# A change to a kernel

A Trainium2 kernel in Tile for eight cores. Each change is traced through the code before it is run; then its result is given, and at the end why.

## The inputs

From the reference program:

~~~python
kernel_name = 'mk_conv_preact_d1_conv_nchw32_7370de'
_drawn_inputs = setup_float32
def setup_float32(seed: int = 0):
    np.random.seed(seed)
    _w = jnp.asarray
    def _rec_inputs():
        import jax
        import jax.numpy as jnp
        _gk = jax.random.key(0)
        x = 1.508e-05 + 1 * jax.random.normal(jax.random.fold_in(_gk, 1), (8, 32, 512, 512), jnp.float32)
        return x
    x = _rec_inputs()
    def _L0_conv_setup():
        import jax, jax.numpy as jnp
        import numpy as np
        LEVELS = 3
        def _wavelet_pyramid(x, levels=LEVELS):
            B, C, H, W = x.shape
            k1 = jnp.array([0.25, 0.5, 0.25], dtype=x.dtype)
            K = jnp.outer(k1, k1)[None, None]
            result = x
            for level in range(levels):
                sh, sw = (H // 2 ** level, W // 2 ** level)
                if min(sh, sw) <= 2:
                    break
                temp = result[:, :, :sh, :sw].reshape(B * C, 1, sh, sw)
                approx = jax.lax.conv_general_dilated(temp, K, window_strides=(1, 1), padding='SAME', dimension_numbers=('NCHW', 'OIHW', 'NCHW'))
                down = approx[:, :, ::2, ::2][:, :, :sh // 2, :sw // 2]
                result = result.at[:, :, :sh // 2, :sw // 2].set(down.reshape(B, C, sh // 2, sw // 2))
            return result
        key = jax.random.key(0)
        x = jax.random.normal(key, (8, 32, 512, 512), dtype=jnp.float32)
        return {'x': x}
    _L0_conv_all = _L0_conv_setup()
    _L0_conv_in = {k: v for k, v in _L0_conv_all.items() if k in ()}
    del _L0_conv_all
    return {
        "x": x,
    }
def setup_float32(seed=0):
    import zlib
    import numpy as np
    out = dict(_drawn_inputs(seed))
    spreads = {}
    factors = {}
    for name, (base, spread) in spreads.items():
        noise = np.random.default_rng([zlib.crc32(name.encode()), seed]).standard_normal(out[name].shape)
        drawn = base * np.exp(spread * noise) if base else spread * noise
        out[name] = jnp.asarray(drawn.astype(out[name].dtype))
    for name, factor in factors.items():
        out[name] = (out[name] * factor).astype(out[name].dtype)
    return out
def setup_inputs():
    return {k: jnp.asarray(v).astype(jnp.bfloat16) for k, v in setup_float32(0).items()}
~~~

## The kernel

This version passes the check below.

~~~python
import numpy as np
from concourse import mybir
import concourse.bass as bass
from concourse.replica_groups import get_cc_xor_peer_info
GROUPS = [list(range(8))]
K = 2
XB = 3
PF = 2
N0 = 3
T = 20
HEAD = 3
COUNT = {1: 20, 4: 20, 5: 20, 2: 17, 3: 16, 6: 16, 7: 16}
ORDER = [1, 4, 5, 2, 3, 6, 7]
EPS = 1e-5
BF, F32 = mybir.dt.bfloat16, mybir.dt.float32
ALU = mybir.AluOpType
ACT = mybir.ActivationFunctionType
def plan():
    g = 0
    steps = []
    for t in range(T):
        row = {}
        if t < N0:
            row[0] = g
            g += 1
        for j in ORDER:
            n, tt, m = COUNT[j] - HEAD, t - HEAD, T - HEAD
            if t < HEAD or ((tt + 1) * n) // m > (tt * n) // m:
                row[j] = g
                g += 1
        steps.append(row)
    assert g == 128, g
    return steps
def input_shard_spec():
    return {}
def low(mask, n):
    out = 0
    while n:
        b = mask & -mask
        out |= b
        mask ^= b
        n -= 1
    return out
def weight_table():
    def sel(off, limit, w):
        m = np.zeros((128, 128), np.float32)
        for c in (0, 64):
            for p in range(limit):
                src = 2 * p + off
                if src >= 0:
                    m[c + src, c + p] = w
        return m
    def keep(limit):
        m = np.zeros((128, 128), np.float32)
        for c in (0, 64):
            for p in range(limit, 64):
                m[c + p, c + p] = 1.0
        return m
    mats, at = [], {}
    def add(key, m):
        at[key] = len(mats)
        mats.append(m)
    add(("keep", 0), keep(32))
    for off in (-1, 0, 1):
        for d in (0, 1):
            if not (off == -1 and d == 0):
                add((0, off, d, 0), sel(off, 32, 0.125 if d == 0 else 0.0625))
    for lev, lim in ((1, 16), (2, 8)):
        add(("keep", lev), keep(lim))
        by = {}
        for off in (-1, 0, 1):
            for d in (0, 1):
                for e in (0, 1):
                    if off == -1 and d == 0:
                        continue
                    w = (0.5 if d == 0 else 0.25) * (0.5 if e == 0 else 0.25)
                    if (off, w) not in by:
                        by[off, w] = len(mats)
                        mats.append(sel(off, lim, w))
                    at[lev, off, d, e] = by[off, w]
    return np.concatenate(mats, axis=1), at
def taps(rows):
    lo, n = rows.start, len(rows)
    off = 0 if lo < 4 else 1
    out = [(lo, n, (2 * lo) % 8, off, 0), (lo, n, (2 * lo + 1) % 8, off, 1)]
    if lo % 4 == 0:
        out.append((lo, 1, 7, off - 1, 1))
        lo, n = lo + 1, n - 1
    if n:
        out.append((lo, n, (2 * lo - 1) % 8, off, 1))
    return out
def kernel(tc, ins, outs):
    nc = tc.nc
    x, out = ins["x"], outs[0]
    xg = x[:].flatten().rearrange("(g p f) -> g p f", g=128, p=128)
    og = out[:].flatten().rearrange("(g p f) -> g p f", g=128, p=128)
    steps = plan()
    P, SP = mybir.EngineType.Pool, mybir.EngineType.SP
    wnp, at = weight_table()
    NW = wnp.shape[1] // 128
    wdram = nc.inline_tensor(wnp.astype(mybir.dt.np(BF)) if hasattr(mybir.dt, "np") else wnp.astype(__import__("ml_dtypes").bfloat16), name="wtab")
    rowc = np.ones((128, 1), np.float32)
    rowc[0] = rowc[64] = 0.75
    cdram = nc.inline_tensor(rowc, name="rowc")
    with tc.tile_pool(name="fix", bufs=1) as fix, tc.tile_pool(name="wk", bufs=2) as wk, \
            tc.tile_pool(name="ps", bufs=1, space=bass.MemoryType.PSUM) as ps, \
            tc.tile_pool(name="ps2", bufs=2, space=bass.MemoryType.PSUM) as ps2:
        xb = [fix.tile([128, 4096], BF, name=f"xb{i}") for i in range(XB)]
        slots = {(j, k): fix.tile([128, 4096], BF, name=f"slot{j}_{k}") for j in ORDER for k in range(K)}
        W = fix.tile([128, NW * 128], BF, name="W")
        rowt = fix.tile([128, 1], F32, name="rowt")
        onesA = fix.tile([128, 128], F32, name="onesA")
        onesB = fix.tile([128, 128], F32, name="onesB")
        dn0s = [fix.tile([128, 8, 258], BF, name=f"dn0_{i}") for i in range(2)]
        dn1s = [fix.tile([128, 8, 130], BF, name=f"dn1_{i}") for i in range(2)]
        nc.vector.memset(onesA[:], 1.0 / 256)
        epst = fix.tile([128, 1], F32, name="epst")
        nc.vector.memset(epst[:], EPS)
        nc.vector.memset(onesB[:], 1.0 / (256 * 2048))
        for d in dn0s + dn1s:
            nc.vector.memset(d[:, :, 0:2], 0.0)
        def wt(key):
            i = at[key]
            return W[:, i * 128:(i + 1) * 128]
        def loads(rank, t):
            if t < T and rank in steps[t]:
                nc.sync.dma_start(out=xb[t % XB][:], in_=xg[steps[t][rank]])
        for arm in tc.SwitchCoreId([SP], n=128):
            for t in range(PF):
                loads(arm.logical % 8, t)
        nc.scalar.dma_start(out=rowt[:], in_=cdram[:])
        nc.scalar.dma_start(out=W[:], in_=wdram[:])
        def compute(t):
            xf = xb[t % XB]
            x3 = xf[:].rearrange("p (s w) -> p s w", s=8)
            dn0, dn1 = dn0s[t % 2], dn1s[t % 2]
            st = wk.tile([128, 4], F32, name="st")
            junk = wk.tile([128, 2048], BF, name="junk", bufs=1)
            nc.scalar.activation(junk[:], xf[:, 0:2048], ACT.Identity, accum_out=st[:, 2:3])
            nc.scalar.activation(junk[:], xf[:, 0:2048], ACT.Square, accum_out=st[:, 3:4])
            bs = wk.tile([128, 4, 6], F32, name="bs")
            for c in range(4):
                nc.vector.bn_stats(bs[:, c, :], xf[:, 2048 + c * 512:2560 + c * 512])
            nc.vector.bn_aggr(st[:, 0:2], bs[:].rearrange("p a b -> p (a b)"))
            nc.vector.scalar_tensor_tensor(st[:, 1:2], st[:, 0:1], st[:, 0:1], st[:, 1:2], ALU.mult, ALU.add)
            sp = ps.tile([128, 2], F32, name="sp")
            nc.tensor.matmul(sp[:], onesA[:], st[:, 0:2], start=True, stop=False)
            nc.tensor.matmul(sp[:], onesB[:], st[:, 2:4], start=False, stop=True)
            h = wk.tile([128, 8, 256], BF, name="h")
            tt = wk.tile([128, 8, 256], BF, name="tt", bufs=1)
            u0 = wk.tile([128, 8, 1], F32, name="u0")
            nc.vector.tensor_tensor(tt[:, :, 1:256], x3[:, :, 1:510:2], x3[:, :, 3:512:2], ALU.add)
            nc.vector.scalar_tensor_tensor(h[:, :, 1:256], x3[:, :, 2:512:2], 2.0, tt[:, :, 1:256], ALU.mult, ALU.add)
            nc.vector.scalar_tensor_tensor(u0[:], x3[:, :, 0:1], 2.0, x3[:, :, 1:2], ALU.mult, ALU.add)
            mv = wk.tile([128, 2], F32, name="mv")
            q = wk.tile([128, 6], F32, name="q")
            nc.vector.tensor_copy(mv[:], sp[:])
            M = mv[:, 0:1]
            nc.vector.tensor_scalar(h[:, :, 0:1], u0[:], M, None, ALU.add)
            nc.vector.scalar_tensor_tensor(q[:, 0:1], M, M, mv[:, 1:2], ALU.mult, ALU.subtract)
            nc.vector.tensor_scalar(q[:, 1:2], q[:, 0:1], -1.0, 0.0, ALU.mult, ALU.max)
            R, B, A, B0 = q[:, 2:3], q[:, 3:4], q[:, 4:5], q[:, 5:6]
            nc.scalar.activation(q[:, 0:1], q[:, 1:2], ACT.Sqrt, bias=epst[:])
            nc.vector.reciprocal(R, q[:, 0:1])
            nc.vector.tensor_scalar(B, M, R, -1.0, ALU.mult, ALU.mult)
            nc.vector.tensor_scalar(A, R, 1.0, None, ALU.add)
            nc.vector.tensor_scalar(B0, B, rowt[:], None, ALU.mult)
            y = wk.tile([128, 8, 512], BF, name="y")
            nc.vector.tensor_scalar(y[:, :, 256:512], x3[:, :, 256:512], A, B, ALU.mult, ALU.add)
            for half in range(2):
                p0 = ps2.tile([128, 4, 256], F32, name="p0")
                for r in (4 * half, 4 * half + 2):
                    o = r - 4 * half
                    nc.tensor.matmul(p0[:, o:o + 2, :], wt(("keep", 0)), x3[:, r:r + 2, 0:256], start=True, stop=False)
                    tp = taps(range(r, r + 2))
                    for i, (lo, n, pl, off, d) in enumerate(tp):
                        lo -= 4 * half
                        nc.tensor.matmul(p0[:, lo:lo + n, :], wt((0, off, d, 0)), h[:, pl:pl + 2 * n - 1:2, :],
                                         start=False, stop=i == len(tp) - 1)
                if half == 0:
                    nc.scalar.activation(dn0[:, 0:1, 2:258], p0[:, 0:1, :], ACT.Identity, bias=B0, scale=R)
                    nc.scalar.activation(dn0[:, 1:4, 2:258], p0[:, 1:4, :], ACT.Identity, bias=B, scale=R)
                else:
                    nc.scalar.activation(dn0[:, 4:8, 2:258], p0[:], ACT.Identity, bias=B, scale=R)
            nc.vector.tensor_tensor(y[:, :, 128:256], x3[:, :, 128:256], dn0[:, :, 130:258], ALU.add)
            def level(lev, src, dst, n, per):
                for r in range(0, 8, per):
                    o = dst[:, r:r + per, :]
                    nc.tensor.matmul(o, wt(("keep", lev)), src[:, r:r + per, 2:2 + n], start=True, stop=False)
                    jobs = [(e, job) for a in range(r, r + per, min(per, 4)) for job in taps(range(a, a + min(per, 4)))
                            for e in (-1, 0, 1)]
                    for i, (e, (lo, m, pl, off, d)) in enumerate(jobs):
                        nc.tensor.matmul(dst[:, lo:lo + m, :], wt((lev, off, d, abs(e))),
                                         src[:, pl:pl + 2 * m - 1:2, 2 + e:2 + e + 2 * n - 1:2],
                                         start=False, stop=i == len(jobs) - 1)
            p1 = ps.tile([128, 8, 128], F32, name="p1")
            level(1, dn0, p1, 128, 4)
            nc.scalar.copy(dn1[:, :, 2:130], p1[:])
            nc.vector.tensor_tensor(y[:, :, 64:128], x3[:, :, 64:128], dn1[:, :, 66:130], ALU.add)
            p2 = ps.tile([128, 8, 64], F32, name="p2")
            level(2, dn1, p2, 64, 8)
            nc.vector.tensor_tensor(y[:, :, 0:64], x3[:, :, 0:64], p2[:], ALU.add)
            return y
        sem_slots = [s[:] for s in slots.values()]
        with tc.collective(replica_groups=GROUPS, shared_outs=sem_slots, sems=8 * K) as cc:
            arr = {(j, k): cc.sems[i * K + k] for i, j in enumerate(ORDER) for k in range(K)}
            cred = [cc.sems[7 * K + k] for k in range(K)]
            sent = {j: 0 for j in range(8)}
            nsend = {j: sum(j in r for r in steps) for j in range(8)}
            for t, row in enumerate(steps):
                y = compute(t)
                yf = y[:].rearrange("p s w -> p (s w)")
                for arm in tc.SwitchCoreId([P, SP], n=128):
                    rank = arm.logical % 8
                    loads(rank, t + PF)
                    if rank == 0:
                        if t == 0:
                            cc.wait_entry_barrier(synchronizes=sem_slots)
                        if 0 in row:
                            nc.sync.dma_start(out=og[row[0]], in_=yf)
                        for j in ORDER:
                            if j in row:
                                k = sent[j] % K
                                sl = slots[(j, k)]
                                p = get_cc_xor_peer_info(arm.logical, j)
                                pj = get_cc_xor_peer_info(arm.logical ^ j, j)
                                cc.wait_inc(arr[(j, k)], bin(pj.peer_dma_mask).count("1"), acquire=[sl[:]])
                                nc.sync.dma_start(out=og[row[j]], in_=sl[:])
                                if sent[j] + K < nsend[j]:
                                    cc.remote_sem_update(cred[k], pid=p.peer_pid, routing_id=p.peer_routing_id,
                                                         dma_engine_mask=low(p.peer_dma_mask, 1), release=[sl[:]])
                    elif rank in row:
                        k = sent[rank] % K
                        p = get_cc_xor_peer_info(arm.logical, rank)
                        if sent[rank] >= K:
                            cc.wait_inc(cred[k], 1, block_collective=True)
                        cc.remote_dma(slots[(rank, k)][:], yf, remote_sem=arr[(rank, k)], pid=p.peer_pid,
                                      routing_id=p.peer_routing_id, dma_engine_mask=p.peer_dma_mask)
                for j in row:
                    sent[j] += 1
~~~

## The check

Each version is built for the chip and then run in the instruction-level simulator with its race detector on. The run must end, and the outputs must be finite and agree with the reference within bounds. A version can fail by a data race, a semaphore race, a deadlock, NaN or inf, wrong values, a read of memory that it has not written, or a refusal by the build. The simulator fills memory that was never written with NaN and refuses most reads of bytes that still belong to an earlier tile. Tile gives a tile its slot at its first write; tiles of one tag take their slots in the order in which the code first writes them, while other ready work may be reordered; a deadlock over slots is found when the kernel is built. The race detector takes semaphore waits and drains, with what follows from them, as order. Queue order serves between TensorE's matmuls and transposes, except in the row-tile case below; on another engine it does not order a compute instruction's write after an earlier compute instruction's read, whatever the distance. It also counts as data races, when nothing orders them, two engines on one PSUM bank and 32-partition quadrant, reads included; two matmuls from different row tiles of one tiling mode into one bank and quadrant; and two Pool instructions in which different Q7 cores both read or both write the same 16 partitions, the cores being counted from each operand's start partition. A wait on an engine's compute instruction covers its earlier compute instructions. Most reads of SBUF or PSUM bytes last written under another tensor's name are refused, padding included.

## Change 1, to the kernel above

~~~diff
--- before.py
+++ after.py
@@ -1,3 +1,4 @@
+import ml_dtypes
 import numpy as np
 from concourse import mybir
 import concourse.bass as bass
@@ -7,14 +8,15 @@
 XB = 3
 PF = 2
 N0 = 3
-T = 20
+COUNT = {1: 19, 4: 19, 5: 19, 2: 17, 3: 17, 6: 17, 7: 17}
+T = max(COUNT.values())
 HEAD = 3
-COUNT = {1: 20, 4: 20, 5: 20, 2: 17, 3: 16, 6: 16, 7: 16}
-ORDER = [1, 4, 5, 2, 3, 6, 7]
+ORDER = [1, 4, 2, 5, 3, 6, 7]
 EPS = 1e-5
 BF, F32 = mybir.dt.bfloat16, mybir.dt.float32
 ALU = mybir.AluOpType
 ACT = mybir.ActivationFunctionType
+ET = mybir.EngineType
 def plan():
     g = 0
     steps = []
@@ -42,33 +44,30 @@
         n -= 1
     return out
 def weight_table():
-    def sel(off, limit, w):
+    mats, at = [], {}
+    def sel(off, limit, w, base=0):
         m = np.zeros((128, 128), np.float32)
         for c in (0, 64):
             for p in range(limit):
-                src = 2 * p + off
-                if src >= 0:
+                src = 2 * p + off - base
+                if 0 <= src < 64:
                     m[c + src, c + p] = w
         return m
-    def keep(limit):
+    for half in (0, 1):
+        for off in (0, 1, -1):
+            for d in (0, 1):
+                if not (off == -1 and d == 0):
+                    at[0, half, off, d] = len(mats)
+                    mats.append(sel(off, 64, 0.125 if d == 0 else 0.0625, 64 * half))
+    for lev, lim in ((1, 32), (2, 16)):
         m = np.zeros((128, 128), np.float32)
         for c in (0, 64):
-            for p in range(limit, 64):
+            for p in range(lim, 64):
                 m[c + p, c + p] = 1.0
-        return m
-    mats, at = [], {}
-    def add(key, m):
-        at[key] = len(mats)
+        at["keep", lev] = len(mats)
         mats.append(m)
-    add(("keep", 0), keep(32))
-    for off in (-1, 0, 1):
-        for d in (0, 1):
-            if not (off == -1 and d == 0):
-                add((0, off, d, 0), sel(off, 32, 0.125 if d == 0 else 0.0625))
-    for lev, lim in ((1, 16), (2, 8)):
-        add(("keep", lev), keep(lim))
         by = {}
-        for off in (-1, 0, 1):
+        for off in (0, 1, -1):
             for d in (0, 1):
                 for e in (0, 1):
                     if off == -1 and d == 0:
@@ -79,44 +78,44 @@
                         mats.append(sel(off, lim, w))
                     at[lev, off, d, e] = by[off, w]
     return np.concatenate(mats, axis=1), at
-def taps(rows):
-    lo, n = rows.start, len(rows)
-    off = 0 if lo < 4 else 1
-    out = [(lo, n, (2 * lo) % 8, off, 0), (lo, n, (2 * lo + 1) % 8, off, 1)]
-    if lo % 4 == 0:
-        out.append((lo, 1, 7, off - 1, 1))
-        lo, n = lo + 1, n - 1
-    if n:
-        out.append((lo, n, (2 * lo - 1) % 8, off, 1))
-    return out
+TAPS = {0: [(0, 2, 0, 0, 0), (0, 2, 1, 0, 1), (0, 1, 3, -1, 1), (1, 1, 1, 0, 1)],
+        2: [(2, 2, 0, 1, 0), (2, 2, 1, 1, 1), (2, 1, 3, 0, 1), (3, 1, 1, 1, 1)]}
 def kernel(tc, ins, outs):
     nc = tc.nc
     x, out = ins["x"], outs[0]
-    xg = x[:].flatten().rearrange("(g p f) -> g p f", g=128, p=128)
-    og = out[:].flatten().rearrange("(g p f) -> g p f", g=128, p=128)
+    def halves(ap):
+        return ap[:].flatten().rearrange("(g c h p f) -> g h c p f", g=128, c=2, h=2, p=64)
+    xg, og = halves(x), halves(out)
     steps = plan()
-    P, SP = mybir.EngineType.Pool, mybir.EngineType.SP
+    P, SP = ET.Pool, ET.SP
     wnp, at = weight_table()
     NW = wnp.shape[1] // 128
-    wdram = nc.inline_tensor(wnp.astype(mybir.dt.np(BF)) if hasattr(mybir.dt, "np") else wnp.astype(__import__("ml_dtypes").bfloat16), name="wtab")
+    N0W = 10
+    wdram = nc.inline_tensor(wnp.astype(ml_dtypes.bfloat16), name="wtab")
     rowc = np.ones((128, 1), np.float32)
     rowc[0] = rowc[64] = 0.75
     cdram = nc.inline_tensor(rowc, name="rowc")
     with tc.tile_pool(name="fix", bufs=1) as fix, tc.tile_pool(name="wk", bufs=2) as wk, \
             tc.tile_pool(name="ps", bufs=1, space=bass.MemoryType.PSUM) as ps, \
             tc.tile_pool(name="ps2", bufs=2, space=bass.MemoryType.PSUM) as ps2:
-        xb = [fix.tile([128, 4096], BF, name=f"xb{i}") for i in range(XB)]
-        slots = {(j, k): fix.tile([128, 4096], BF, name=f"slot{j}_{k}") for j in ORDER for k in range(K)}
+        xb = [[fix.tile([128, 2048], BF, name=f"xb{i}_{h}") for h in range(2)] for i in range(XB)]
+        slots = {(j, h, k): fix.tile([128, 2048], BF, name=f"slot{j}_{h}_{k}")
+                 for j in ORDER for h in range(2) for k in range(K)}
         W = fix.tile([128, NW * 128], BF, name="W")
         rowt = fix.tile([128, 1], F32, name="rowt")
         onesA = fix.tile([128, 128], F32, name="onesA")
+        onesA0 = fix.tile([128, 128], F32, name="onesA0")
         onesB = fix.tile([128, 128], F32, name="onesB")
-        dn0s = [fix.tile([128, 8, 258], BF, name=f"dn0_{i}") for i in range(2)]
-        dn1s = [fix.tile([128, 8, 130], BF, name=f"dn1_{i}") for i in range(2)]
-        nc.vector.memset(onesA[:], 1.0 / 256)
+        dn0s = [fix.tile([128, 4, 258], BF, name=f"dn0_{i}") for i in range(2)]
+        dn1s = [fix.tile([128, 4, 130], BF, name=f"dn1_{i}") for i in range(2)]
         epst = fix.tile([128, 1], F32, name="epst")
+        warm = fix.tile([128, 1], F32, name="warm")
         nc.vector.memset(epst[:], EPS)
-        nc.vector.memset(onesB[:], 1.0 / (256 * 2048))
+        nc.scalar.activation(warm[:], epst[:], ACT.Sqrt)
+        N = 128 * 4096
+        nc.vector.memset(onesA0[:], 2560.0 / N)
+        nc.vector.memset(onesB[:], 1.0 / N)
+        nc.vector.memset(onesA[:], 2048.0 / N)
         for d in dn0s + dn1s:
             nc.vector.memset(d[:, :, 0:2], 0.0)
         def wt(key):
@@ -124,117 +123,161 @@
             return W[:, i * 128:(i + 1) * 128]
         def loads(rank, t):
             if t < T and rank in steps[t]:
-                nc.sync.dma_start(out=xb[t % XB][:], in_=xg[steps[t][rank]])
+                for h in range(2):
+                    xh = xb[t % XB][h]
+                    src = xg[steps[t][rank], h]
+                    if t == 0:
+                        for f in (0, 1024):
+                            nc.sync.dma_start(out=xh[:, f:f + 1024], in_=src[:, :, f:f + 1024])
+                    else:
+                        nc.sync.dma_start(out=xh[:], in_=src)
         for arm in tc.SwitchCoreId([SP], n=128):
-            for t in range(PF):
-                loads(arm.logical % 8, t)
-        nc.scalar.dma_start(out=rowt[:], in_=cdram[:])
-        nc.scalar.dma_start(out=W[:], in_=wdram[:])
-        def compute(t):
-            xf = xb[t % XB]
-            x3 = xf[:].rearrange("p (s w) -> p s w", s=8)
+            loads(arm.logical % 8, 0)
+        nc.sync.dma_start(out=W[:, 0:N0W * 128], in_=wdram[:, 0:N0W * 128])
+        nc.sync.dma_start(out=rowt[:], in_=cdram[:])
+        nc.sync.dma_start(out=W[:, N0W * 128:], in_=wdram[:, N0W * 128:])
+        S = {}
+        def stats(t):
+            xt, xo = xb[t % XB]
+            junk = wk.tile([128, 2048], BF, name="junk", bufs=1)
+            bs = wk.tile([128, 5, 6], F32, name="bs")
+            st = wk.tile([128, 6], F32, name="st")
+            sp = ps.tile([128, 2], F32, name="sp")
+            if t == 0:
+                act = [xt[:, 0:1024], xo[:, 1536:2048]]
+                dve = [xt[:, 1024:1536], xt[:, 1536:2048], xo[:, 0:512], xo[:, 512:1024], xo[:, 1024:1536]]
+            else:
+                act = [xo[:]]
+                dve = [xt[:, c:c + 512] for c in range(0, 2048, 512)]
+            for i, a in enumerate(act):
+                n = a.shape[1]
+                nc.scalar.activation(junk[:, 0:n], a, ACT.Identity, accum_out=st[:, 2 + 2 * i:3 + 2 * i])
+            yield
+            for i, a in enumerate(act):
+                n = a.shape[1]
+                nc.scalar.activation(junk[:, 0:n], a, ACT.Square, accum_out=st[:, 3 + 2 * i:4 + 2 * i])
+            yield
+            for i, a in enumerate(dve):
+                nc.vector.bn_stats(bs[:, i, :], a)
+            nc.vector.bn_aggr(st[:, 0:2], bs[:, 0:len(dve), :].rearrange("p a b -> p (a b)"))
+            nc.vector.scalar_tensor_tensor(st[:, 1:2], st[:, 0:1], st[:, 0:1], st[:, 1:2], ALU.mult, ALU.add)
+            yield
+            nc.tensor.matmul(sp[:], (onesA0 if t == 0 else onesA)[:], st[:, 0:2], start=True, stop=False)
+            for i in range(len(act)):
+                nc.tensor.matmul(sp[:], onesB[:], st[:, 2 + 2 * i:4 + 2 * i], start=False, stop=i == len(act) - 1)
+            S[t] = sp
+            yield
+        def body(t):
+            last = t == T - 1
+            xs = [a[:].rearrange("p (s w) -> p s w", s=4) for a in xb[t % XB]]
             dn0, dn1 = dn0s[t % 2], dn1s[t % 2]
-            st = wk.tile([128, 4], F32, name="st")
-            junk = wk.tile([128, 2048], BF, name="junk", bufs=1)
-            nc.scalar.activation(junk[:], xf[:, 0:2048], ACT.Identity, accum_out=st[:, 2:3])
-            nc.scalar.activation(junk[:], xf[:, 0:2048], ACT.Square, accum_out=st[:, 3:4])
-            bs = wk.tile([128, 4, 6], F32, name="bs")
-            for c in range(4):
-                nc.vector.bn_stats(bs[:, c, :], xf[:, 2048 + c * 512:2560 + c * 512])
-            nc.vector.bn_aggr(st[:, 0:2], bs[:].rearrange("p a b -> p (a b)"))
-            nc.vector.scalar_tensor_tensor(st[:, 1:2], st[:, 0:1], st[:, 0:1], st[:, 1:2], ALU.mult, ALU.add)
-            sp = ps.tile([128, 2], F32, name="sp")
-            nc.tensor.matmul(sp[:], onesA[:], st[:, 0:2], start=True, stop=False)
-            nc.tensor.matmul(sp[:], onesB[:], st[:, 2:4], start=False, stop=True)
-            h = wk.tile([128, 8, 256], BF, name="h")
-            tt = wk.tile([128, 8, 256], BF, name="tt", bufs=1)
+            sp = S.pop(t)
+            nxt = iter(()) if last else stats(t + 1)
+            h = [wk.tile([128, 4, 256], BF, name=f"h{i}") for i in range(2)]
+            tt = [wk.tile([128, 4, 256], BF, name=f"tt{i}", bufs=1) for i in range(2)]
             u0 = wk.tile([128, 8, 1], F32, name="u0")
-            nc.vector.tensor_tensor(tt[:, :, 1:256], x3[:, :, 1:510:2], x3[:, :, 3:512:2], ALU.add)
-            nc.vector.scalar_tensor_tensor(h[:, :, 1:256], x3[:, :, 2:512:2], 2.0, tt[:, :, 1:256], ALU.mult, ALU.add)
-            nc.vector.scalar_tensor_tensor(u0[:], x3[:, :, 0:1], 2.0, x3[:, :, 1:2], ALU.mult, ALU.add)
+            def horiz_a(i):
+                x3 = xs[i]
+                nc.vector.tensor_tensor(tt[i][:, :, 1:256], x3[:, :, 1:510:2], x3[:, :, 3:512:2], ALU.add)
+                nc.vector.scalar_tensor_tensor(u0[:, 4 * i:4 * i + 4], x3[:, :, 0:1], 2.0, x3[:, :, 1:2], ALU.mult, ALU.add)
+            def horiz_b(i):
+                nc.vector.scalar_tensor_tensor(h[i][:, :, 1:256], xs[i][:, :, 2:512:2], 2.0, tt[i][:, :, 1:256],
+                                               ALU.mult, ALU.add)
+            horiz_a(0)
             mv = wk.tile([128, 2], F32, name="mv")
             q = wk.tile([128, 6], F32, name="q")
             nc.vector.tensor_copy(mv[:], sp[:])
             M = mv[:, 0:1]
-            nc.vector.tensor_scalar(h[:, :, 0:1], u0[:], M, None, ALU.add)
+            R, B, A, B0 = q[:, 2:3], q[:, 3:4], q[:, 4:5], q[:, 5:6]
             nc.vector.scalar_tensor_tensor(q[:, 0:1], M, M, mv[:, 1:2], ALU.mult, ALU.subtract)
             nc.vector.tensor_scalar(q[:, 1:2], q[:, 0:1], -1.0, 0.0, ALU.mult, ALU.max)
-            R, B, A, B0 = q[:, 2:3], q[:, 3:4], q[:, 4:5], q[:, 5:6]
             nc.scalar.activation(q[:, 0:1], q[:, 1:2], ACT.Sqrt, bias=epst[:])
             nc.vector.reciprocal(R, q[:, 0:1])
             nc.vector.tensor_scalar(B, M, R, -1.0, ALU.mult, ALU.mult)
             nc.vector.tensor_scalar(A, R, 1.0, None, ALU.add)
+            yb = wk.tile([128, 2048], BF, name="yb")
+            yt = wk.tile([128, 2048], BF, name="yt")
+            y3 = yt[:].rearrange("p (s w) -> p s w", s=4)
+            nc.vector.tensor_scalar(yb[:], xb[t % XB][1][:], A, B, ALU.mult, ALU.add)
+            nc.scalar.activation(y3[:, :, 256:512], xs[0][:, :, 256:512], ACT.Identity, bias=B, scale=A)
+            horiz_b(0)
+            horiz_a(1)
+            horiz_b(1)
+            for i in range(2):
+                nc.vector.tensor_scalar(h[i][:, :, 0:1], u0[:, 4 * i:4 * i + 4], M, None, ALU.add)
             nc.vector.tensor_scalar(B0, B, rowt[:], None, ALU.mult)
-            y = wk.tile([128, 8, 512], BF, name="y")
-            nc.vector.tensor_scalar(y[:, :, 256:512], x3[:, :, 256:512], A, B, ALU.mult, ALU.add)
-            for half in range(2):
-                p0 = ps2.tile([128, 4, 256], F32, name="p0")
-                for r in (4 * half, 4 * half + 2):
-                    o = r - 4 * half
-                    nc.tensor.matmul(p0[:, o:o + 2, :], wt(("keep", 0)), x3[:, r:r + 2, 0:256], start=True, stop=False)
-                    tp = taps(range(r, r + 2))
-                    for i, (lo, n, pl, off, d) in enumerate(tp):
-                        lo -= 4 * half
-                        nc.tensor.matmul(p0[:, lo:lo + n, :], wt((0, off, d, 0)), h[:, pl:pl + 2 * n - 1:2, :],
-                                         start=False, stop=i == len(tp) - 1)
-                if half == 0:
+            p0 = ps2.tile([128, 4, 256], F32, name="p0")
+            for r in (0, 2):
+                jobs = [(i, job) for i in range(2) for job in TAPS[r]]
+                for n, (i, (lo, m, pl, off, d)) in enumerate(jobs):
+                    nc.tensor.matmul(p0[:, lo:lo + m, :], wt((0, i, off, d)), h[i][:, pl:pl + 2 * m - 1:2, :],
+                                     start=n == 0, stop=n == len(jobs) - 1)
+                if r == 0:
                     nc.scalar.activation(dn0[:, 0:1, 2:258], p0[:, 0:1, :], ACT.Identity, bias=B0, scale=R)
-                    nc.scalar.activation(dn0[:, 1:4, 2:258], p0[:, 1:4, :], ACT.Identity, bias=B, scale=R)
+                    nc.scalar.activation(dn0[:, 1:2, 2:258], p0[:, 1:2, :], ACT.Identity, bias=B, scale=R)
                 else:
-                    nc.scalar.activation(dn0[:, 4:8, 2:258], p0[:], ACT.Identity, bias=B, scale=R)
-            nc.vector.tensor_tensor(y[:, :, 128:256], x3[:, :, 128:256], dn0[:, :, 130:258], ALU.add)
-            def level(lev, src, dst, n, per):
-                for r in range(0, 8, per):
-                    o = dst[:, r:r + per, :]
-                    nc.tensor.matmul(o, wt(("keep", lev)), src[:, r:r + per, 2:2 + n], start=True, stop=False)
-                    jobs = [(e, job) for a in range(r, r + per, min(per, 4)) for job in taps(range(a, a + min(per, 4)))
-                            for e in (-1, 0, 1)]
-                    for i, (e, (lo, m, pl, off, d)) in enumerate(jobs):
-                        nc.tensor.matmul(dst[:, lo:lo + m, :], wt((lev, off, d, abs(e))),
-                                         src[:, pl:pl + 2 * m - 1:2, 2 + e:2 + e + 2 * n - 1:2],
-                                         start=False, stop=i == len(jobs) - 1)
-            p1 = ps.tile([128, 8, 128], F32, name="p1")
-            level(1, dn0, p1, 128, 4)
+                    nc.scalar.activation(dn0[:, 2:4, 2:258], p0[:, 2:4, :], ACT.Identity, bias=B, scale=R)
+            next(nxt, None)
+            def level(lev, src, dst, n):
+                nc.tensor.matmul(dst[:], wt(("keep", lev)), src[:, :, 2:2 + n], start=True, stop=False)
+                jobs = [(e, job) for r in (0, 2) for job in TAPS[r] for e in (-1, 0, 1)]
+                for i, (e, (lo, m, pl, off, d)) in enumerate(jobs):
+                    nc.tensor.matmul(dst[:, lo:lo + m, :], wt((lev, off, d, abs(e))),
+                                     src[:, pl:pl + 2 * m - 1:2, 2 + e:2 + e + 2 * n - 1:2],
+                                     start=False, stop=i == len(jobs) - 1)
+            p1 = ps.tile([128, 4, 128], F32, name="p1")
+            level(1, dn0, p1, 128)
             nc.scalar.copy(dn1[:, :, 2:130], p1[:])
-            nc.vector.tensor_tensor(y[:, :, 64:128], x3[:, :, 64:128], dn1[:, :, 66:130], ALU.add)
-            p2 = ps.tile([128, 8, 64], F32, name="p2")
-            level(2, dn1, p2, 64, 8)
-            nc.vector.tensor_tensor(y[:, :, 0:64], x3[:, :, 0:64], p2[:], ALU.add)
-            return y
+            next(nxt, None)
+            next(nxt, None)
+            nc.vector.tensor_tensor(y3[:, :, 128:256], xs[0][:, :, 128:256], dn0[:, :, 130:258], ALU.add)
+            nc.vector.tensor_tensor(y3[:, :, 64:128], xs[0][:, :, 64:128], dn1[:, :, 66:130], ALU.add)
+            p2 = ps.tile([128, 4, 64], F32, name="p2")
+            level(2, dn1, p2, 64)
+            nc.vector.tensor_tensor(y3[:, :, 0:64], xs[0][:, :, 0:64], p2[:], ALU.add)
+            next(nxt, None)
+            return yt, yb
         sem_slots = [s[:] for s in slots.values()]
-        with tc.collective(replica_groups=GROUPS, shared_outs=sem_slots, sems=8 * K) as cc:
-            arr = {(j, k): cc.sems[i * K + k] for i, j in enumerate(ORDER) for k in range(K)}
-            cred = [cc.sems[7 * K + k] for k in range(K)]
+        with tc.collective(replica_groups=GROUPS, shared_outs=sem_slots, sems=14 * K + 2 * K) as cc, \
+                tc.manual_schedule(engines={ET.DVE, ET.Activation, ET.PE}):
+            arr = {key: cc.sems[i] for i, key in enumerate(slots)}
+            cred = {(h, k): cc.sems[14 * K + h * K + k] for h in range(2) for k in range(K)}
             sent = {j: 0 for j in range(8)}
             nsend = {j: sum(j in r for r in steps) for j in range(8)}
+            for _ in stats(0):
+                pass
             for t, row in enumerate(steps):
-                y = compute(t)
-                yf = y[:].rearrange("p s w -> p (s w)")
+                y = body(t)
                 for arm in tc.SwitchCoreId([P, SP], n=128):
                     rank = arm.logical % 8
+                    if t == 0:
+                        loads(rank, 1)
                     loads(rank, t + PF)
-                    if rank == 0:
-                        if t == 0:
-                            cc.wait_entry_barrier(synchronizes=sem_slots)
-                        if 0 in row:
-                            nc.sync.dma_start(out=og[row[0]], in_=yf)
-                        for j in ORDER:
-                            if j in row:
-                                k = sent[j] % K
-                                sl = slots[(j, k)]
-                                p = get_cc_xor_peer_info(arm.logical, j)
-                                pj = get_cc_xor_peer_info(arm.logical ^ j, j)
-                                cc.wait_inc(arr[(j, k)], bin(pj.peer_dma_mask).count("1"), acquire=[sl[:]])
-                                nc.sync.dma_start(out=og[row[j]], in_=sl[:])
-                                if sent[j] + K < nsend[j]:
-                                    cc.remote_sem_update(cred[k], pid=p.peer_pid, routing_id=p.peer_routing_id,
-                                                         dma_engine_mask=low(p.peer_dma_mask, 1), release=[sl[:]])
-                    elif rank in row:
-                        k = sent[rank] % K
-                        p = get_cc_xor_peer_info(arm.logical, rank)
-                        if sent[rank] >= K:
-                            cc.wait_inc(cred[k], 1, block_collective=True)
-                        cc.remote_dma(slots[(rank, k)][:], yf, remote_sem=arr[(rank, k)], pid=p.peer_pid,
-                                      routing_id=p.peer_routing_id, dma_engine_mask=p.peer_dma_mask)
+                    if rank == 0 and t == 0:
+                        cc.wait_entry_barrier(synchronizes=sem_slots)
+                    for h in (1, 0):
+                        if rank == 0:
+                            if 0 in row:
+                                nc.sync.dma_start(out=og[row[0], h], in_=y[h][:])
+                            for j in ORDER:
+                                if j in row:
+                                    k = sent[j] % K
+                                    sl = slots[(j, h, k)]
+                                    p = get_cc_xor_peer_info(arm.logical, j)
+                                    pj = get_cc_xor_peer_info(arm.logical ^ j, j)
+                                    cc.wait_inc(arr[(j, h, k)], bin(pj.peer_dma_mask).count("1"), acquire=[sl[:]])
+                                    nc.sync.dma_start(out=og[row[j], h], in_=sl[:])
+                                    if sent[j] + K < nsend[j]:
+                                        cc.remote_sem_update(cred[(h, k)], pid=p.peer_pid,
+                                                             routing_id=p.peer_routing_id,
+                                                             dma_engine_mask=low(p.peer_dma_mask, 1), release=[sl[:]])
+                        elif rank in row:
+                            k = sent[rank] % K
+                            p = get_cc_xor_peer_info(arm.logical, rank)
+                            if sent[rank] >= K:
+                                cc.wait_inc(cred[(h, k)], 1, block_collective=True)
+                            cc.remote_dma(slots[(rank, h, k)][:], y[h][:], remote_sem=arr[(rank, h, k)],
+                                          pid=p.peer_pid, routing_id=p.peer_routing_id,
+                                          dma_engine_mask=p.peer_dma_mask)
                 for j in row:
                     sent[j] += 1
~~~

### Trace

1. The hunks, in order.
- Imports and constants: `COUNT`, `T = max(COUNT.values())` = 19, `ORDER`, `ET`.
- `weight_table`: level 0 gets one matrix set per half; the limits become 64, 32 and 16; `TAPS` replaces `taps`.
- DRAM views: `halves` gives `[g, h, c, p, f]`.
- Tiles: `xb` and `slots` split into halves of [128, 2048]; `dn0s` and `dn1s` go to 4 rows; new `onesA0`, `warm`.
- `loads`: two halves, and quarters for `t == 0`. The prologue now loads step 0 only. W is loaded in two parts on SP.
- `stats` becomes a generator, `body` replaces `compute`, and `S` carries `sp`.
- Collective: 32 semaphores, keys `(j, h, k)`, per-half credits, `manual_schedule` for DVE, Activation and PE.
- Step loop: `loads(rank, 1)` is issued in the arm at t = 0, after `body(0)`.

2. Plan. Three ranks at 19 give 57, four at 17 give 68, and `N0` gives 3: 128, as the assertion asks. For 19, n = m = 16, so one group every step; for 17, n = 14 over 16 steps, plus 3 in the head. Closed by the arithmetic.

3. Weights. Level 0 adds (0,0), (0,1), (1,0), (1,1), (-1,1) per half: 5 × 2 = 10, which matches `N0W = 10`. Each later level has one keep matrix and 3 + 3 + 2 = 8 distinct selections, so 9 × 2 = 18 and NW = 28. The two W DMAs cover columns 0:1280 and 1280:3584, the whole tile.

4. Geometry. f = 67108864 / (128·2·2·64) = 2048, so a partition of a half holds 4 rows of 512 and p covers 256 rows. Output row 4p+s of level 0 centres on input row 8p+2s: s = 0, 1 fall in partition 2p at rows 0, 2, and s = 2, 3 in 2p+1 at rows 0, 2. `TAPS[0]` has (0,2,0,0,0), (0,2,1,0,1), (0,1,3,-1,1), (1,1,1,0,1), which is that and its two vertical neighbours; `TAPS[2]` agrees. For half 1, `src = 2 * p + off - base`: p = 32 with off = -1 gives -1, rejected by `0 <= src < 64`, while half 0 has src 63. The seam is covered once. Levels 1 and 2 keep p ≥ 32 and p ≥ 16, matching 128 and 64 output rows at 4 rows each. The e = 1 slice at level 1 is 3:258:2, 128 elements ending at index 257, inside 258.

5. PSUM. `p0` takes 4 KiB, two banks, with two buffers: 4 banks. `sp`, `p1`, `p2` take one each: 7 of 8. Each r in (0, 2) starts a group over 2·256·4 = 2048 bytes, its own bank, and `start=n == 0` covers all 512 columns. The PSUM page of the Trainium skill says that the first matmul clears its whole bank; no other group is open in that bank. Closed.

6. Statistics constants. At t = 0 the Activation parts are 1024 + 512 elements and the DVE parts 5 × 512 = 2560, together 4096; `onesA0` is 2560/N. Later, 2048 and 2048, with `onesA` 2048/N. `st` columns 2:4 and 4:6 are written at t = 0, and only 2:4 are read later. No unwritten column is read.

7. Generator counts. `stats` yields four times: after the Identity accumulations, after Square, after the bn part, after the matmuls with `S[t] = sp`. `body` calls `next(nxt, None)` once after p0, twice after the dn1 copy, once at the end: four. So `S[t+1]` exists when `body(t + 1)` does `S.pop(t)`. `sp` has one buffer, and `nc.vector.tensor_copy(mv[:], sp[:])` of step t precedes the matmul of step t+1. Closed.

8. Who writes `xb` before `stats` reads it? First trip, by hand. The prologue reads `loads(arm.logical % 8, 0)`: only `xb[0]` is written. `for _ in stats(0)` reads `xb[0]`: written. Then t = 0 runs `y = body(t)`, and inside it `nxt = iter(()) if last else stats(t + 1)` is `stats(1)`, whose first line is `xt, xo = xb[t % XB]` = `xb[1]`.

9. During `body(0)` the four `next` calls issue the Identity and Square activations over `xo[:]` of `xb[1][1]`, and four `bn_stats` over `xt` of `xb[1][0]`. Is there an earlier writer of `xb[1]`? The only writers are in `loads`. `if t == 0: loads(rank, 1)` stands in the arm after `y = body(t)` returns. So in traced order the first access to both halves of `xb[1]` is a read.

10. Could reordering rescue it? Dependencies follow the order of the code: the later load is a write after a read, so it must wait for the reads in `stats(1)`; it cannot become their producer. `manual_schedule` pins Activation and DVE in that order besides. The old prologue ran `for t in range(PF)`, loading 0 and 1 before any compute; that write is what was removed. All eight ranks are in the head at t = 1 except that rank 0 is there by `N0 = 3`, so every core reads `xb[1]` unwritten.

11. Is this only step 1? At t = 0 the arm also loads step 2 into `xb[2]`, before `body(1)` reads it in `stats(2)`. At t = 8 the arm loads step 10 into `xb[1]`, before `body(9)` calls `stats(10)`. Step 18, the last, is loaded at t = 16, and `body(17)` runs `stats(18)`. Only `xb[1]` at the first trip lacks its writer. Had it been let through, `sp` of step 1 would be NaN from the fill.

12. Remaining places. Semaphores: `arr` takes 0 to 27 and `cred` 28 + 2h + k up to 31, within 14·2 + 2·2 = 32. Sender and rank 0 both run h in (1, 0), and each sender waits on its own credit for that (h, k); rank 0 returns it only while `sent[j] + K < nsend[j]`. Counts balance. DMA shapes: `[128, 2048]` against `[2, 64, 2048]` have equal elements and order; whether the builder accepts unequal ranks is not in the printed lines. SBUF for slots and `xb` is unchanged in bytes.

13. Weighing. The unwritten read of `xb[1]` in `stats(1)` is certain on every schedule and on every core, and it is met before any output of step 1. Semaphores, banks, weights and geometry hold. The forecast is a failure by reading memory never written; the less likely labels are a refusal at build because the tile has no slot at that read, or the NaN being reported first.

Verdict before the run: it reads memory that it has not written, or goes out of bounds (chance of passing: 4 in 100).

### Result

The version read memory that it had not written, or went out of bounds.

~~~text
concourse.bass_interp.WorkerFailure: Worker process crashed during simulation: 1 (exit code 1), 2 (exit code 1), 3 (exit code 1), 4 (exit code 1), 5 (exit code 1), 6 (exit code 1), 7 (exit code 1), 8 (exit code 1)
Worker 1 raised RuntimeError: Attempt to read data for sbuf tensor xb1_0_108 (id: 8) accessed memory that's uninitialized
(The other workers' errors are in this exception's `raised`, and on stderr.)
~~~

## Trying a fix

Step 9 found this fault. The message's `xb1_0` is `xb[1][0]`, read by the `bn_stats` calls of `stats(1)` inside `body(0)`, before `loads(rank, 1)`. All eight workers crashed; `xb[1][1]` has the same slip. One prologue load, placed behind W, supplies both halves.

~~~diff
--- before.py
+++ after.py
@@ -137,4 +137,6 @@
         nc.sync.dma_start(out=rowt[:], in_=cdram[:])
         nc.sync.dma_start(out=W[:, N0W * 128:], in_=wdram[:, N0W * 128:])
+        for arm in tc.SwitchCoreId([SP], n=128):
+            loads(arm.logical % 8, 1)
         S = {}
         def stats(t):
@@ -251,6 +253,4 @@
                 for arm in tc.SwitchCoreId([P, SP], n=128):
                     rank = arm.logical % 8
-                    if t == 0:
-                        loads(rank, 1)
                     loads(rank, t + PF)
                     if rank == 0 and t == 0:
~~~

Every rank is in `steps[1]`, so both halves of `xb[1]` get a writer before `stats(1)` reads them. Later steps are loaded two ahead, one body before their statistics. The patch adds no tile and no semaphore, and step 0's loads and W stay first. What remains is a second fault in the split slots, the credits or the interleaved schedule that the crash hid; the recounted weights and counts speak against one. Chance of passing: 85 in 100.

The patched version passed the check.

The pass confirms that `xb[1]` now has a writer before `stats(1)` and that no second fault was hidden behind the crash; the patched version was not run on a chip. The patch cures the fault, and no other place needs mending. It gives up only the late placement of step 1's load. The forecast's "one body before their statistics" is inexact: no whole body lies between, since the arm at t loads step t + 2 and `body(t + 1)` computes its statistics.

## Why change 1 failed

The deciding rule is that Tile tracks dependencies in the order in which the code is traced, so a load written after a read waits for that read and cannot be its source; the check refuses most reads of unwritten bytes, those of `stats(1)` among them. Before the change, the prologue's `for t in range(PF)` loaded `xb[1]` before any statistics read it. A chip would be harmed too: nothing in the code puts step 1's data there before the statistics read it, so they would come from stale bytes (not run).

The trace in hindsight. Step 9 decided it, and steps 8 and 10 support it. Step 10 is right that all eight ranks have a group at t = 1, but its "so every core reads `xb[1]` unwritten" does not follow from that: `body(t)` and `stats(t + 1)` stand outside the arms, so every core runs them whether or not its rank is in the row. The conclusion that every core reads it stands. The patched version settles the doubt of step 12 about `[128, 2048]` against `[2, 64, 2048]`: those DMAs stand in it unchanged and were accepted.

To carry over. When a change computes the next step's statistics inside the current step's body, check that the next step's load is written in the code before those statistics, above all on the first trip, which no earlier arm can supply.
